# A change to a kernel

A Trainium2 kernel in raw Bass. Each change is traced through the code before it is run; then its result is given, and at the end why.

## The inputs

From the reference program:

~~~python
kernel_name = 'mk_recurrent_d1_jaxref_r8_fd75f4'
~~~

The reference program's inputs, by name, type and shape:

~~~text
L0_attn_hidden: float32 [2, 1024, 128]
L0_attn_norm1_w: float32 [128]
L0_attn_norm2_w: float32 [128]
L0_attn_g_wq: float32 [128, 128]
L0_attn_g_kv_down: float32 [128, 32]
L0_attn_g_k_up: float32 [32, 32]
L0_attn_g_v_up: float32 [32, 32]
L0_attn_g_wo: float32 [128, 128]
L0_attn_l_wq: float32 [128, 128]
L0_attn_l_wk: float32 [128, 32]
L0_attn_l_wv: float32 [128, 32]
L0_attn_l_wo: float32 [128, 128]
L0_ffn_router_weight: float32 [8, 128]
L0_ffn_router_bias: float32 [8]
L0_ffn_gate_up_proj: float32 [8, 512, 128]
L0_ffn_gate_up_proj_bias: float32 [8, 512]
L0_ffn_down_proj: float32 [8, 128, 256]
L0_ffn_down_proj_bias: float32 [8, 128]
~~~

## The kernel

This version passes the check below. Parts that the changes do not touch are left out, as marked.

~~~python
import concourse.bass as bass
from concourse import mybir
from contextlib import ExitStack
B, S, D = 2, 1024, 128
T = S // 128
H, KVH, HD = 16, 4, 8
J = H // KVH
WIN = 32
E, I = 8, 256
TOPK = 4
LIMIT, ALPHA = 7.0, 1.702
LN_EPS, RMS_EPS = 1e-5, 1e-6
HEADS = H + KVH
QK = HEADS * HD
PROJ = QK + KVH * HD
PARTS = 4
QKSCALE = 64.0
EXP_SCALE = 1.0 / (QKSCALE * QKSCALE * HD ** 0.5)
MAGIC = float(0x5F3759DF)
CH = 512
NCH = S // CH
IT = I // 128
WSCALE = 32.0
ACC = WSCALE * WSCALE
HU = NCH * E * IT
UNITS = [(b, t, kt) for b in range(B) for t in range(T) for kt in [t] + list(range(t))]
NU, NG = len(UNITS), len(UNITS) // B
ENDS = {u: UNITS[u][0] * T + UNITS[u][1] for u in range(NU) if u + 1 == NU or UNITS[u + 1][:2] != UNITS[u][:2]}
TURNS = {}
for end, tile in sorted(ENDS.items()):
    TURNS[max([end + 2] + [step + 2 for step in TURNS])] = tile
STAGES = [(b, ph) for ph in ("g", "l") for b in range(B)]
HT = T // 2
HH = HT * HEADS
LJ = 5 * T - 1
NQ, NR, NL = 11, 5, 5
NW = (4 * E + 2 * E) // 4
NGUW = E
def local_job(t, k):
    return 5 * t + k - (1 if t > 0 else 0)
def schedule():
    def spread(main, side):
        out, at = [], 0
        for i, m in enumerate(main):
            to = (i + 1) * len(side) // len(main)
            out += [m] + side[at:to]
            at = to
        return out
    def Q(qh, ks=range(NQ)):
        return [("Q", qh, k) for k in ks]
    def R(b):
        return [("R", b, k) for k in range(NR)]
    def G(lo, hi):
        return [("G", u) for u in range(lo, hi)]
    def result(b):
        return [("O", b * NCH + c) for c in range(NCH)]
    steps = []
    weights = [("W", n) for n in range(NW + 1)]
    steps += Q(0, range(3)) + spread(Q(0, range(3, NQ)), weights)
    steps += Q(1, range(2))
    steps += spread(G(-1, 9), Q(1, range(2, NQ)))
    steps += spread(G(9, NG), R(0) + Q(2) + Q(3))
    steps += spread(G(NG, NU), R(1) + Q(4) + Q(5))
    fills = []
    for n in range(B * HU + 2):
        fills += [("F", n, 0), ("F", n, 1)]
        g, r = divmod(n - 2, E * IT)
        if n >= 2 and r == E * IT - 1:
            fills += [("Y", g, 0), ("Y", g, 1)]
    local = [[("L", t, k) for k in range(NL)] for t in range(B * T + 1)]
    first = spread(sum(local[:T], []), Q(6) + Q(7))
    others = G(NU, NU + 4) + first + local[T] + result(0) + sum(local[T + 1:], [])
    steps += spread(fills, others)
    steps += result(B - 1)
    return steps
def gated_attention_moe_kernel(nc, hidden, n1, n2, g_wq, g_kvd, g_ku, g_vu, g_wo, l_wq, l_wk, l_wv, l_wo,
                               r_w, r_b, gu_w, gu_b, dn_w, dn_b, c32, c16, out):
    fp32, fp16, i32 = mybir.dt.float32, mybir.dt.float16, mybir.dt.int32
    ALU = mybir.AluOpType
    ACT = mybir.ActivationFunctionType
    AXX = mybir.AxisListType.X
    SCHEDULE = schedule()
    ctx = ExitStack()
    with ctx:
        def sb(name, shape, dt=fp32):
            return ctx.enter_context(nc.sbuf_tensor(name, shape, dt))
        def sem(name):
            return ctx.enter_context(nc.semaphore(name))
# ... lines 89 to 123 left out
        msq = sb("msq", [128, HH])
        rn = sb("rn", [128, HH])
        stk = sb("stk", [128, HH, PARTS, HD], fp16)
        qT = sb("qT", [128, B, T, J * 128], fp16)
        kz = sb("kz", [128, B, KVH, S], fp16)
        v = sb("v", [128, B, T, KVH, 32])
        P = sb("P", [128, 3, KVH * 512])
        Pp = sb("Pp", [128, 2, 512])
        oT = sb("oT", [128, 2, 512])
        on = sb("on", [128, 2, 128])
        onT = sb("onT", [128, 2, 128])
        rec = sb("rec", [128, 2, H])
        lg = sb("lg", [128, T, E])
        pair_gt = sb("pair_gt", [128, T * E * E])
        pair_eq = sb("pair_eq", [128, T * E * E])
        rank = sb("rank", [128, T * E])
        cw = sb("cw", [128, T, E])
        mx = sb("mx", [128, 2, T])
        wT = sb("wT", [E, B, S])
        wb = sb("wb", [128, E, CH])
        gate = sb("gate", [128, 2, CH])
        sig = sb("sig", [128, 2, CH])
        up = sb("up", [128, 2, CH])
        aw = sb("aw", [128, 2, CH])
        yT = sb("yT", [128, CH])
# ... lines 149 to 152 left out
        ps = ctx.enter_context(nc.psum_tensor("ps", [128, 4096], fp32))
        def bank(i, n=1):
            return ps[:, i * 512:(i + n) * 512]
        PAIR = [bank(0, 2), bank(4, 2)]
        OB = [bank(2), bank(6)]
        M = bank(3)
        SIDE = bank(7)
        LS, LO = bank(0), bank(2)
        RING = [bank(4), bank(5), bank(6)]
        Y = bank(7)
        def q_banks(qh):
            if qh == 0:
                return [bank(0), bank(1), bank(2), bank(3), bank(0), bank(1), bank(2)]
            return [SIDE if qh < 6 else bank(1)] * 7
        w_dram = nc.dram_tensor("combine_rows", [B, E, S], fp32, kind="Internal").ap()
# ... lines 168 to 192 left out
        s_qTs = sem("qT_written")
        s_lg = sem("logits_done")
        s_lgs = sem("logits_written")
        s_lx = sem("logits_shifted")
        s_le = sem("logits_exp")
        s_cw = sem("combine_done")
        s_wtp = sem("combine_transposed")
        s_wts = sem("wT_written")
        s_wst = sem("combine_stored")
# ... lines 202 to 220 left out
        s_gm = sem("gate_limited")
        s_th = sem("tanh_done")
# ... lines 223 to 235 left out
        def _(sp):
            def load_x(b, h):
                sp.dma_start(xs[:, b, h * HT:(h + 1) * HT, :],
                             hidden[b, h * HT * 128:(h + 1) * HT * 128, :].rearrange("(t p) d -> p t d", p=128)).then_inc(s_x[2 * b + h], 16)
            load_x(0, 0)
            for dst, src in ((kvd[:, :], g_kvd), (k32[:, :], c32), (kvu[:, 0:32], g_ku), (kvu[:, 32:64], g_vu),
                             (norm_w["g"][:, :], n1.rearrange("(p o) -> p o", o=1)), (wq_in["g"][:, :], g_wq),
                             (rw_in[:, :], r_w), (rb[:, :], r_b.rearrange("(o e) -> o e", o=1).to_broadcast([128, E]))):
                sp.dma_start(dst, src).then_inc(s_prep, 16)
            load_x(0, 1)
            for dst, src in ((gub_in[:, :], gu_b.rearrange("e (m j) -> (e m) j", j=128)), (dnb[:, :], dn_b),
                             (gu_in, gu_w.rearrange("e (m j) d -> j (e m) d", j=128)),
                             (dn_in, dn_w.rearrange("e d i -> d e i"))):
                sp.dma_start(dst, src).then_inc(s_ffn, 16)
            for dst, src in ((k16[:, :], c16), (norm_w["l"][:, :], n2.rearrange("(p o) -> p o", o=1)), (wo["g"][:, :], g_wo),
                             (wq_in["l"][:, :], l_wq), (wkv_in[:, 0:32], l_wk), (wkv_in[:, 32:64], l_wv), (wo["l"][:, :], l_wo)):
                sp.dma_start(dst, src).then_inc(s_att, 16)
            for b in range(1, B):
                for h in range(2):
                    load_x(b, h)
            for b in range(B):
                sp.wait_ge(s_wts, 2 * (b + 1))
                sp.dma_start(w_dram[b, :, :], wT[:, b, :]).then_inc(s_wst, 16)
            for g in range(B * NCH):
                b, c = divmod(g, NCH)
                sp.wait_ge(s_wst, 16 * (b + 1) if B == 1 else 16 * B)
                for half in range(2):
                    if g > 0:
                        sp.wait_ge(s_aw, (g - 1) * E * IT + (half + 1) * E * IT // 2)
                    es = slice(half * E // 2, (half + 1) * E // 2)
                    sp.dma_start(wb[:, es, :], w_dram[b, es, c * CH:(c + 1) * CH].rearrange("(o e) s -> o e s", o=1)
                                 .to_broadcast([128, E // 2, CH])).then_inc(s_wb[half], 16)
                done = [g - NCH, g - NCH + 1] if c == 0 and g > 0 else [g - 1, g] if g == B * NCH - 1 else []
                for r in done:
                    sp.wait_ge(s_out, r + 1)
                    rb_, rc = divmod(r, NCH)
                    sp.dma_start(out[rb_, rc * CH:(rc + 1) * CH, :].rearrange("(t p) d -> p t d", p=128),
                                 ys[:, rc * CH // 128:(rc + 1) * CH // 128, :]).then_inc(s_st, 16)
            sp.wait_ge(s_st, B * NCH * 16)
        @block.tensor
        def _(pe):
# ... lines 277 to 281 left out
            def weights(n):
# ... lines 283 to 286 left out
                if n >= NW:
                    return
                if n >= 3:
                    pe.wait_ge(s_te, n - 2)
                    if n - 3 < NGUW:
                        pe.wait_ge(s_tl, n - 2)
                for i in range(4):
                    m = 4 * n + i
                    src = gu_in[:, m, :] if m < 4 * E else dn_in[:, (m - 4 * E) // IT, ((m - 4 * E) % IT) * 128:((m - 4 * E) % IT + 1) * 128]
                    last = nc.tensor.transpose(RING[n % 3][:, i * 128:(i + 1) * 128], src, ident)
                last.then_inc(s_tp, 1)
            def qkv(qh, k):
                q, h = divmod(qh, 2)
                b, ph = STAGES[q]
                XT, PR0, PR1, LG, KT, QT0, QT1 = q_banks(qh)
                if k == 2:
                    if ph == "g":
                        pe.wait_ge(s_xn, qh + 1)
                    else:
                        pe.wait_ge(s_x1, b * T + (h + 1) * HT)
                    if qh > 0:
                        pe.wait_ge(s_qTs, 2 * qh)
                    if qh == 1:
                        pe.wait_ge(s_pe_, 6)
                    if qh in (4, 2):
                        pe.wait_ge(s_wts, qh)
                    if qh == 6:
                        pe.wait_ge(s_ex, 2 * NU)
                    for i in range(HT):
                        last = nc.tensor.transpose(XT[:, i * 128:(i + 1) * 128], x[:, b, h * HT + i, :], ident)
                    last.then_inc(s_xtp, 1)
                if k == 3 or k == 4:
                    i = k - 3
                    if k == 3:
                        pe.wait_ge(s_xts, qh + 1)
                        if qh == 0:
                            pe.wait_ge(s_pe_, 4)
                        if qh == 4:
                            pe.wait_ge(s_pe_, 7)
                    else:
                        pe.wait_ge(s_pev, 2 * qh + 1)
                    for j in range(2):
# ... lines 329 to 337 left out
                def turn(dst, t, head):
                    return nc.tensor.transpose(dst, stk[:, t * HEADS + head:t * HEADS + head + KVH, :, :].rearrange("p a b d -> p (a b d)"),
                                               k16[:, :])
                if k == 8:
# ... lines 342 to 347 left out
                if k == 9 or k == 10:
                    i = k - 9
                    if qh > 0:
                        pe.wait_ge(*((s_kTs, qh + 1) if i == 0 else (s_qTs, 2 * qh + 1)))
                    for a in range(2):
                        for j in range(J):
                            at = a * 512 + j * 128
                            last = turn((QT0, QT1)[i].bitcast(fp16)[:, at:at + 128], 2 * i + a, j * KVH)
                    last.then_inc(s_qt, 1)
            def router(b, k):
                if k >= 3:
                    i = k - 3
                    if i == 0:
                        pe.wait_ge(s_cw, b + 1)
                        pe.wait_ge(s_qTs, 4 * b + 4)
                    else:
                        pe.wait_ge(s_wts, 2 * b + 1)
                    for j in range(HT):
                        last = nc.tensor.transpose(SIDE[0:E, j * 128:(j + 1) * 128], cw[:, i * HT + j, :], ident)
                    last.then_inc(s_wtp, 1)
            def scores(u, part):
                b, t, kt = UNITS[u]
                if kt == t and t in (0, HT) and part == 0:
                    pe.wait_ge(s_kTs, 2 * b + 1 + t // HT)
                    pe.wait_ge(s_qTs, 2 * (2 * b + 1 + t // HT))
                if u == 0 and part == 1:
                    pe.wait_ge(s_te, NW)
                    pe.wait_ge(s_tl, NGUW)
                if u > 0:
                    pe.wait_ge(s_ex, 2 * u + part - 1)
                for c in (2 * part, 2 * part + 1):
                    last = nc.tensor.matmul(PAIR[part][:, (c % 2) * 512:(c % 2 + 1) * 512], kz[:, b, c, kt * 128:(kt + 1) * 128],
                                            qT[:, b, t, :], start=True, stop=True)
                last.then_inc(s_sc, 1)
# ... lines 382 to 394 left out
            def o_transpose(p):
                if p > 0:
                    pe.wait_ge(s_x1, p)
                pe.wait_ge(s_o, p + 1)
                for j in range(J):
                    last = nc.tensor.transpose(M[:, j * 128:(j + 1) * 128], oT[:, p % 2, j * 128:(j + 1) * 128], ident)
                last.then_inc(s_ot, 1)
            def on_transpose(p):
                pe.wait_ge(s_on, p + 1)
                nc.tensor.transpose(M[:, 0:128], on[:, p % 2, :], ident).then_inc(s_ont, 1)
            def project_out(p):
                pe.wait_ge(s_ons, p + 1)
                nc.tensor.matmul(M[:, 128:256], onT[:, p % 2, :], wo["g" if p < B * T else "l"][:, :], start=True, stop=True).then_inc(s_wo, 1)
            def global_step(u):
                if u - 2 in TURNS:
                    project_out(TURNS[u - 2])
                if u + 1 < NU:
                    scores(u + 1, 0)
                if u - 1 in TURNS:
                    on_transpose(TURNS[u - 1])
                if 0 <= u - 1 < NU:
                    pv(u - 1)
                if u in TURNS:
                    o_transpose(TURNS[u])
                if u + 1 < NU:
                    scores(u + 1, 1)
            def local_scores(lt, k):
                b, t = divmod(lt, T)
                n = b * LJ + local_job(t, k)
                if n == 0:
                    pe.wait_ge(s_ex, 2 * NU)
                else:
                    pe.wait_ge(s_lex, n)
                if k == 0 and t in (0, HT):
                    qh = 2 * (B + b) + t // HT
                    pe.wait_ge(s_kTs, qh + 1)
                    pe.wait_ge(s_qTs, 2 * qh + 2)
                if k < 4:
                    last = nc.tensor.matmul(LS, kz[:, b, k, t * 128:(t + 1) * 128], qT[:, b, t, :], start=True, stop=True)
# ... lines 434 to 439 left out
            def local_pv(lt):
                b, t = divmod(lt, T)
                pe.wait_ge(s_o, B * T + lt)
                pe.wait_ge(s_lmk, b * LJ + local_job(t, 4 if t else 3) + 1)
                for c in range(KVH):
                    last = nc.tensor.matmul(LO[32 * c:32 * c + 32, :], v[:, b, t, c, :], P[:, lt % 3, c * 512:(c + 1) * 512],
                                            start=True, stop=t == 0)
                if t > 0:
                    for c in range(KVH):
                        last = nc.tensor.matmul(LO[32 * c:32 * c + 32, :].rearrange("p (j q) -> p j q", q=128)[:, :, 0:WIN],
                                                v[:, b, t - 1, c, :], Pp[:, lt % 2, c * 128:(c + 1) * 128], start=False, stop=True)
                last.then_inc(s_lpv, 1)
# ... lines 452 to 464 left out
            def ffn(n, part):
                g, r = divmod(n, E * IT)
                e, i = divmod(r, IT)
                b, x0 = g // NCH, (g % NCH) * CH
                def hidden(quarter, m, done):
                    if m >= 3:
                        pe.wait_ge(s_gs if (m - 3) % 2 == 0 else s_us, (m - 3) // 2 + 1)
                    for w, src in ((guh, xh), (guh, xl), (gul, xh)):
                        last = nc.tensor.matmul(RING[m % 3], w[:, 4 * e + quarter, :], src[:, b, x0:x0 + CH],
                                                start=(w, src) == (guh, xh), stop=w is gul)
                    last.then_inc(done, 1)
                if n == 0 and part == 0:
                    pe.wait_ge(s_ex, 2 * NU)
                if n % HU == 0 and n < B * HU and part == 0:
                    pe.wait_ge(s_xl, 2 * b + 2)
                    pe.wait_ge(s_xh, 2 * b + 2)
                if n < B * HU and part == 0:
                    if n == 1:
                        pe.wait_ge(s_o, B * T)
                    hidden(i, 2 * n, s_g)
                if n < B * HU and part == 1:
                    hidden(IT + i, 2 * n + 1, s_u)
                if n >= 2 and part == 1:
                    g, r = divmod(n - 2, E * IT)
                    if r == 0 and g > 0:
                        pe.wait_ge(s_yd, g)
                    if n == 2:
                        pe.wait_ge(s_qTs, 12)
                    pe.wait_ge(s_aw, n - 1)
                    nc.tensor.matmul(Y, dnT[:, r, :], aw[:, n % 2, :], start=r == 0, stop=False).then_inc(s_dn, 1)
                    if r == E * IT - 1:
                        c = g % NCH
                        nc.tensor.matmul(Y, dnb[:, :], wT[:, g // NCH, c * CH:(c + 1) * CH], start=False, stop=True).then_inc(s_y, 1)
            def y_back(g, k):
                if k == 1:
                    pe.wait_ge(s_ys, g + 1)
                    for i in range(CH // 128):
                        last = nc.tensor.transpose(Y[:, i * 128:(i + 1) * 128], yT[:, i * 128:(i + 1) * 128], ident)
                    last.then_inc(s_yt, 1)
            steps = {"Q": qkv, "R": router, "G": global_step, "L": local_step, "F": ffn, "Y": y_back, "W": weights}
            for kind, *args in SCHEDULE:
                if kind in steps:
                    steps[kind](*args)
        @block.scalar
        def _(act):
            def weights(n):
                if n >= NW:
                    return
                act.wait_ge(s_tp, n + 1)
                if n < NGUW:
                    nc.scalar.activation(guh[:, 4 * n:4 * n + 4, :].rearrange("p a b -> p (a b)"), RING[n % 3], ACT.Copy,
                                         scale=WSCALE).then_inc(s_te, 1)
                else:
                    m = 4 * (n - NGUW)
                    nc.scalar.activation(dnT[:, m:m + 4, :].rearrange("p a b -> p (a b)"), RING[n % 3], ACT.Copy,
                                         scale=0.5).then_inc(s_te, 1)
            def qkv(qh, k):
                q, h = divmod(qh, 2)
                b, ph = STAGES[q]
                banks = q_banks(qh)
                if k == 2:
                    act.wait_ge(s_xtp, qh + 1)
                    if qh > 0:
                        act.wait_ge(s_prj, 2 * qh)
                        act.wait_ge(s_lg, min(qh, 2 * B))
                        act.wait_ge(s_xl, min(qh, 2 * B))
                    nc.scalar.activation(xT[:, :], banks[0], ACT.Copy).then_inc(s_xts, 1)
                if k == 3 and ph == "g":
                    act.wait_ge(s_xts, qh + 1)
                    nc.scalar.activation(xh[:, b, h * HT * 128:(h + 1) * HT * 128], xT[:, :], ACT.Copy, scale=WSCALE).then_inc(s_xh, 1)
                if k in (9, 10) and qh in (0, 6, 7):
                    i = k - 9
                    act.wait_ge(s_qt, 2 * qh + i + 1)
                    if qh == 6:
                        act.wait_ge(s_pv, NU)
                    t = h * HT + 2 * i
                    nc.scalar.activation(qT[:, b, t:t + 2, :].rearrange("p a b -> p (a b)"), banks[5 + i].bitcast(fp16),
                                         ACT.Copy).then_inc(s_qTs, 1)
            def router(b, k):
                if k == 1:
                    act.wait_ge(s_lx, b + 1)
                    if b > 0:
                        act.wait_ge(s_wts, 2 * b)
                    nc.scalar.activation(cw[:, :, :], lg[:, :, :], ACT.Exp).then_inc(s_le, 1)
            def global_step(u):
                if 0 <= u < NU:
                    for part in range(2):
                        act.wait_ge(s_sc, 2 * u + part + 1)
                        if part == 0 and u >= 3:
                            act.wait_ge(s_pv, u - 2)
                        nc.scalar.activation(P[:, u % 3, part * 1024:(part + 1) * 1024], PAIR[part], ACT.Exp,
                                             scale=EXP_SCALE).then_inc(s_ex, 1)
            def local_step(lt, k):
                if lt < B * T and (k < 4 or lt % T):
                    b, t = divmod(lt, T)
                    if lt == 0 and k == 0:
                        act.wait_ge(s_pv, NU)
                    if lt >= 3 and k == 0:
                        act.wait_ge(s_lpv, lt - 2)
                    act.wait_ge(s_lsc, b * LJ + local_job(t, k) + 1)
                    if k < 4:
                        nc.scalar.activation(P[:, lt % 3, k * 512:(k + 1) * 512], LS, ACT.Exp, scale=EXP_SCALE).then_inc(s_lex, 1)
                    else:
                        nc.scalar.activation(Pp[128 - WIN:128, lt % 2, :], LS[128 - WIN:128, :], ACT.Exp,
                                             scale=EXP_SCALE).then_inc(s_lex, 1)
                if lt > 0 and k == 1:
                    p = B * T + lt - 1
                    act.wait_ge(s_lpv, lt)
                    act.wait_ge(s_ot, p - 1)
                    nc.scalar.activation(oT[:, p % 2, :], LO, ACT.Copy).then_inc(s_o, 1)
            def ffn(n, part):
                if n >= B * HU:
                    return
                e, i = (n // IT) % E, n % IT
                if part == 0:
                    act.wait_ge(s_g, n + 1)
                    if n >= 2:
                        act.wait_ge(s_a, n - 1)
                    nc.scalar.activation(gate[:, n % 2, :], RING[(2 * n) % 3], ACT.Identity, scale=1.0 / ACC,
                                         bias=gub[:, e, i:i + 1]).then_inc(s_gs, 1)
                else:
                    act.wait_ge(s_gm, n + 1)
                    nc.scalar.activation(sig[:, n % 2, :], gate[:, n % 2, :], ACT.Tanh, scale=ALPHA / 2).then_inc(s_th, 1)
                    act.wait_ge(s_u, n + 1)
                    if n >= 2:
                        act.wait_ge(s_aw, n - 1)
                    nc.scalar.activation(up[:, n % 2, :], RING[(2 * n + 1) % 3], ACT.Identity, scale=1.0 / ACC,
                                         bias=gub[:, e, IT + i:IT + i + 1]).then_inc(s_us, 1)
            def y_back(g, k):
                if k == 0:
                    act.wait_ge(s_y, g + 1)
                    nc.scalar.activation(yT[:, :], Y, ACT.Copy).then_inc(s_ys, 1)
                else:
                    c = g % NCH
                    act.wait_ge(s_yt, g + 1)
                    if c == 0 and g > 0:
                        act.wait_ge(s_st, g * 16)
                    nc.scalar.activation(ys[:, c * CH // 128:(c + 1) * CH // 128, :].rearrange("p t d -> p (t d)"), Y, ACT.Tanh,
                                         scale=0.5).then_inc(s_yth, 1)
            steps = {"Q": qkv, "R": router, "G": global_step, "L": local_step, "F": ffn, "Y": y_back, "W": weights}
            for kind, *args in SCHEDULE:
                if kind in steps:
                    steps[kind](*args)
        @block.gpsimd
        def _(pool):
# ... lines 610 to 618 left out
            def qkv(qh, k):
                h, ph = qh % 2, STAGES[qh // 2][1]
                if k == 4:
                    pool.wait_ge(s_pev, 2 * qh + 2)
                    if qh > 0:
                        pool.wait_ge(s_stk, qh)
                    nc.gpsimd.tensor_tensor(sq[:, :, :], qk[:, :, :], qk[:, :, :], ALU.mult).then_inc(s_sq, 1)
                    heads = lambda a: a[:, :, :].rearrange("p (t h) d -> p t h d", t=HT)
                    cos = rope[ph][:, h * HT * HD:(h + 1) * HT * HD].rearrange("p (t o d) -> p t o d", t=HT, o=1) \
                        .to_broadcast([128, HT, HEADS, HD])
                    nc.gpsimd.tensor_tensor(heads(rot), heads(qk), cos, ALU.mult).then_inc(s_cos, 1)
            def global_step(u):
                if 0 <= u < NU and UNITS[u][1] == UNITS[u][2]:
                    for part in range(2):
                        pool.wait_ge(s_ex, 2 * u + part + 1)
                        p = P[:, u % 3, part * 1024:(part + 1) * 1024].rearrange("p (h q) -> p h q", q=128)
                        nc.gpsimd.affine_select(out=p, in_=p, compare_op=ALU.is_ge, fill=0.0, base=0,
                                                pattern=[[0, 8], [1, 128]], channel_multiplier=-1).then_inc(s_mk, 1)
            def local_step(lt, k):
                if lt < B * T and (k < 4 or lt % T):
                    b, t = divmod(lt, T)
                    pool.wait_ge(s_lex, b * LJ + local_job(t, k) + 1)
                    if k < 4:
                        p = P[:, lt % 3, k * 512:(k + 1) * 512].rearrange("p (h q) -> p h q", q=128)
                        nc.gpsimd.affine_select(out=p, in_=p, compare_op=ALU.is_ge, fill=0.0, base=0,
                                                pattern=[[0, J], [1, 128]], channel_multiplier=-1).then_inc(s_plink, 1)
                        pool.wait_ge(s_plink, 3 + 4 * lt + k)
                        nc.gpsimd.affine_select(out=p, in_=p, compare_op=ALU.is_ge, fill=0.0, base=WIN - 1,
                                                pattern=[[0, J], [-1, 128]], channel_multiplier=1).then_inc(s_lmk, 1)
                    else:
                        p = Pp[:, lt % 2, :].rearrange("p (h q) -> p h q", q=WIN)
                        nc.gpsimd.affine_select(out=p, in_=p, compare_op=ALU.is_ge, fill=0.0, base=WIN - 129,
                                                pattern=[[0, H], [-1, WIN]], channel_multiplier=1).then_inc(s_lmk, 1)
            def ffn(n, part):
                if part == 0 and 1 <= n <= B * HU:
                    m = n - 1
                    g, r = divmod(m, E * IT)
                    e = r // IT
                    if r % (E * IT // 2) == 0:
                        pool.wait_ge(s_wb[2 * r // (E * IT)], 16 * (g + 1))
                    pool.wait_ge(s_a, m + 1)
                    if m >= 2:
                        pool.wait_ge(s_dn, m - 1)
                    nc.gpsimd.tensor_tensor(aw[:, m % 2, :], up[:, m % 2, :], wb[:, e, :], ALU.mult).then_inc(s_aw, 1)
            steps = {"Q": qkv, "G": global_step, "L": local_step, "F": ffn}
            for kind, *args in SCHEDULE:
                if kind in steps:
                    steps[kind](*args)
        @block.vector
        def _(dve):
            linked = [0]
            def link(ins):
                ins.then_inc(s_link, 1)
                linked[0] += 1
                dve.wait_ge(s_link, linked[0])
            def rsqrt(y, x, n):
                t0, t1 = ntmp[:, 0, 0:n], ntmp[:, 1, 0:n]
                link(nc.vector.tensor_scalar(y.bitcast(i32), x.bitcast(i32), -0.5, MAGIC, ALU.mult, ALU.add))
                for _ in range(3):
                    link(nc.vector.scalar_tensor_tensor(t0, y, -0.5, y, ALU.mult, ALU.mult))
                    link(nc.vector.tensor_tensor(t1, t0, x, ALU.mult))
                    link(nc.vector.scalar_tensor_tensor(y, t1, 1.5, y, ALU.add, ALU.mult))
            def bcast(ap, n):
                m = ap.shape[1]
                return ap.rearrange("p (m o) -> p m o", o=1).to_broadcast([128, m, n])
            flat = lambda a: a[:, :, :].rearrange("p a d -> p (a d)")
            def projection_weights(ph):
                return nc.vector.tensor_scalar(wproj[ph][:, 0:H * HD].rearrange("p (j c d) -> p j c d", j=J, c=KVH),
                                               wq_in[ph][:, :].rearrange("p (c j d) -> p j c d", j=J, c=KVH),
                                               norm_w[ph][:, 0:1], None, ALU.mult)
            def weights(n):
                if n == 1:
                    dve.wait_ge(s_pw, 4)
                    bT = SIDE[:, 256:256 + 4 * E].rearrange("p (e m) -> p e m", m=4)
                    nc.vector.tensor_copy(gub[:, :, 0:IT], bT[:, :, 0:IT]).then_inc(s_pe_, 1)
                    nc.vector.tensor_scalar(gub[:, :, IT:2 * IT], bT[:, :, IT:2 * IT], 1.0, None, ALU.add).then_inc(s_pe_, 1)
                if 1 <= n <= NGUW:
                    m = n - 1
                    dve.wait_ge(s_te, m + 1)
                    nc.vector.scalar_tensor_tensor(gul[:, 4 * m:4 * m + 4, :].rearrange("p a b -> p (a b)"), RING[m % 3], WSCALE,
                                                   guh[:, 4 * m:4 * m + 4, :].rearrange("p a b -> p (a b)"), ALU.mult,
                                                   ALU.subtract).then_inc(s_tl, 1)
                if n == NW:
                    dve.wait_ge(s_att, 7 * 16)
# ... lines 703 to 705 left out
            def qkv(qh, k):
# ... lines 707 to 737 left out
                if k == 3 or k == 4:
# ... lines 739 to 741 left out
                    if ph == "l" and h == 0:
                        dve.wait_ge(s_pv, (b + 1) * NG)
                    dve.wait_ge(s_prj, 2 * qh + i + 1)
                    src = banks[1 + i][:, 0:2 * PROJ].rearrange("p (t n) -> p t n", t=2)
# ... lines 746 to 765 left out
                if k == 6:
                    dve.wait_ge(s_cos, qh + 1)
                    link(nc.vector.tensor_tensor(flat(rot), flat(rot), flat(rtmp), ALU.add))
                    link(nc.vector.tensor_tensor(rot[:, :, :], rot[:, :, :], bcast(rn[:, :], HD), ALU.mult))
                    if qh > 0:
                        dve.wait_ge(s_qt, 2 * qh)
                    link(nc.vector.tensor_copy(stk[:, :, 0, :], rot[:, :, :]))
                if k == 7:
                    link(nc.vector.tensor_tensor(stk[:, :, 3, :], rot[:, :, :], stk[:, :, 0, :], ALU.subtract))
                    st = stk[:, :, :, :].rearrange("p (t h) w d -> p t h w d", t=HT)
                    nc.vector.tensor_copy(st[:, :, 0:H, 1, :], st[:, :, 0:H, 0, :])
# ... lines 777 to 779 left out
                if k == 8:
                    dve.wait_ge(s_kt, qh + 1)
                    at = h * HT * 128
                    for c in range(KVH):
                        last = nc.vector.tensor_copy(kz[32 * c:32 * c + 32, b, c, at:at + HT * 128],
                                                     banks[4].bitcast(fp16)[32 * c:32 * c + 32, 0:HT * 128])
                    last.then_inc(s_kTs, 1)
                if k in (9, 10) and qh in (1, 2, 3, 4, 5):
                    i = k - 9
                    dve.wait_ge(s_qt, 2 * qh + i + 1)
                    t = h * HT + 2 * i
                    nc.vector.tensor_copy(qT[:, b, t:t + 2, :].rearrange("p a b -> p (a b)"), banks[5 + i].bitcast(fp16)).then_inc(s_qTs, 1)
                if ph == "g":
                    if k == 5:
                        dve.wait_ge(s_lg, qh + 1)
                        rbb = rb[:, :].rearrange("p (o e) -> p o e", o=1).to_broadcast([128, HT, E])
                        nc.vector.tensor_tensor(lg[:, h * HT:(h + 1) * HT, :], banks[3][:, 0:HT * E].rearrange("p (t e) -> p t e", e=E),
                                                rbb, ALU.add).then_inc(s_lgs, 1)
                    if k == (9 if qh == 0 else 4):
                        dve.wait_ge(s_xh, qh + 1)
                        at = slice(h * HT * 128, (h + 1) * HT * 128)
                        nc.vector.scalar_tensor_tensor(xl[:, b, at], xT[:, :], WSCALE, xh[:, b, at], ALU.mult, ALU.subtract).then_inc(s_xl, 1)
            def router(b, k):
                lgf = lg[:, :, :].rearrange("p t e -> p (t e)")
                gt, eq = pair_gt[:, :], pair_eq[:, :]
                if k == 0:
                    dve.wait_ge(s_lgs, 2 * b + 2)
                    mine = bcast(lgf, E).rearrange("p (t e) f -> p t e f", t=T)
                    other = lg[:, :, :].rearrange("p t (o e) -> p t o e", o=1).to_broadcast([128, T, E, E])
                    cube = lambda a: a.rearrange("p (t e f) -> p t e f", t=T, e=E)
                    nc.vector.tensor_tensor(cube(gt), other, mine, ALU.is_gt)
                    link(nc.vector.tensor_tensor(cube(eq), other, mine, ALU.is_equal))
                    link(nc.vector.tensor_reduce(mx[:, 0, :], lg[:, :, :], AXX, ALU.max))
                    nc.vector.tensor_tensor(lg[:, :, :], lg[:, :, :], bcast(mx[:, 0, :], E), ALU.subtract).then_inc(s_lx, 1)
                if k == 1:
                    before = earlier.rearrange("p (o e) -> p o e", o=1).to_broadcast([128, T, E * E])
                    rows = eq.rearrange("p (t e) -> p t e", t=T)
                    link(nc.vector.tensor_tensor(rows, rows, before, ALU.mult))
                    link(nc.vector.tensor_tensor(gt, gt, eq, ALU.add))
                    link(nc.vector.tensor_reduce(rank[:, :], gt.rearrange("p (a f) -> p a f", f=E), AXX, ALU.add))
                if k == 2:
                    dve.wait_ge(s_le, b + 1)
                    cwf = cw[:, :, :].rearrange("p t e -> p (t e)")
                    link(nc.vector.scalar_tensor_tensor(cwf, rank[:, :], TOPK - 0.5, cwf, ALU.is_lt, ALU.mult))
                    link(nc.vector.tensor_reduce(mx[:, 0, :], cw[:, :, :], AXX, ALU.add))
                    link(nc.vector.reciprocal(mx[:, 1, :], mx[:, 0, :]))
                    nc.vector.tensor_tensor(cw[:, :, :], cw[:, :, :], bcast(mx[:, 1, :], E), ALU.mult).then_inc(s_cw, 1)
                if k >= 3:
                    i = k - 3
                    dve.wait_ge(s_wtp, 2 * b + i + 1)
                    nc.vector.tensor_copy(wT[:, b, i * HT * 128:(i + 1) * HT * 128], SIDE[0:E, :]).then_inc(s_wts, 1)
            def o_normalise(p):
                dve.wait_ge(s_ot, p + 1)
                o = M.rearrange("p (j c d) -> p j c d", j=J, c=KVH)
                link(nc.vector.reciprocal(rec[:, p % 2, :].rearrange("p (j c) -> p j c", j=J), o[:, :, :, HD]))
                nc.vector.tensor_tensor(on[:, p % 2, :].rearrange("p (c j d) -> p j c d", c=KVH, j=J), o[:, :, :, 0:HD],
                                        rec[:, p % 2, :].rearrange("p (j c o) -> p j c o", j=J, o=1).to_broadcast([128, J, KVH, HD]),
                                        ALU.mult).then_inc(s_on, 1)
            def on_evacuate(p):
                dve.wait_ge(s_ont, p + 1)
                nc.vector.tensor_copy(onT[:, p % 2, :], M[:, 0:128]).then_inc(s_ons, 1)
            def residual(p):
                dve.wait_ge(s_wo, p + 1)
                xt = x[:, (p // T) % B, p % T, :]
                nc.vector.tensor_tensor(xt, M[:, 128:256], xt, ALU.add).then_inc(s_x1, 1)
            def global_step(u):
                if u - 2 in TURNS:
                    residual(TURNS[u - 2])
                if u - 1 in TURNS:
                    on_evacuate(TURNS[u - 1])
                if u in TURNS:
                    o_normalise(TURNS[u])
                if u - 1 in ENDS:
                    p = ENDS[u - 1]
                    dve.wait_ge(s_pv, u)
                    nc.vector.tensor_copy(oT[:, p % 2, :], OB[p % 2]).then_inc(s_o, 1)
            def local_step(lt, k):
                if lt > 0:
                    p = B * T + lt - 1
                    if k == 2:
                        o_normalise(p)
                    if k == 3:
                        on_evacuate(p)
                    if k == 4:
                        residual(p)
            def ffn(n, part):
                if 1 <= n <= B * HU and part == 0:
                    m = n - 1
                    dve.wait_ge(s_us, m + 1)
                    nc.vector.tensor_scalar(up[:, m % 2, :], up[:, m % 2, :], 1.0 + LIMIT, 1.0 - LIMIT, ALU.min, ALU.max)
                    dve.wait_ge(s_th, m + 1)
                    link(nc.vector.scalar_tensor_tensor(sig[:, m % 2, :], sig[:, m % 2, :], 1.0, gate[:, m % 2, :], ALU.add, ALU.mult))
                    nc.vector.tensor_tensor(up[:, m % 2, :], up[:, m % 2, :], sig[:, m % 2, :], ALU.mult).then_inc(s_a, 1)
                if n < B * HU and part == 0:
                    dve.wait_ge(s_gs, n + 1)
                    nc.vector.tensor_scalar(gate[:, n % 2, :], gate[:, n % 2, :], LIMIT, None, ALU.min).then_inc(s_gm, 1)
            def y_back(g, k):
                if k == 1:
                    c = g % NCH
                    dve.wait_ge(s_yth, g + 1)
                    y = ys[:, c * CH // 128:(c + 1) * CH // 128, :].rearrange("p t d -> p (t d)")
                    nc.vector.scalar_tensor_tensor(y, y, 1.0, Y, ALU.add, ALU.mult).then_inc(s_yd, 1)
            def result(g):
                b, c = divmod(g, NCH)
                ts = slice(c * CH // 128, (c + 1) * CH // 128)
                part = lambda a: a.rearrange("p t d -> p (t d)")
                y = part(ys[:, ts, :])
                dve.wait_ge(s_x1, (B + b) * T + (c + 1) * CH // 128)
                dve.wait_ge(s_yd, g + 1)
                link(nc.vector.scalar_tensor_tensor(y, y, 0.5, part(x[:, b, ts, :]), ALU.mult, ALU.mult))
                nc.vector.tensor_tensor(y, y, part(xs[:, b, ts, :]), ALU.add).then_inc(s_out, 1)
            dve.wait_ge(s_pw, 2)
            nc.vector.tensor_copy(kvdT[:, :], SIDE[0:32, 0:128]).then_inc(s_pe_, 1)
# ... lines 893 to 895 left out
            nc.vector.tensor_scalar(wproj["g"][:, H * HD:PROJ], SIDE[:, 128:192], norm_w["g"][:, 0:1], None, ALU.mult).then_inc(s_pe_, 1)
            steps = {"Q": qkv, "R": router, "G": global_step, "L": local_step, "F": ffn, "Y": y_back, "W": weights, "O": result}
            for kind, *args in SCHEDULE:
                if kind in steps:
                    steps[kind](*args)
_INS = ["L0_attn_hidden", "L0_attn_norm1_w", "L0_attn_norm2_w", "L0_attn_g_wq", "L0_attn_g_kv_down", "L0_attn_g_k_up",
# ... lines 902 to 904 left out
def _constants():
    import numpy as np
    f = np.float32
    parts = [np.eye(128, dtype=f), np.tile(np.tril(np.ones((E, E), f), -1).reshape(1, -1), (128, 1))]
    for base in (1000000.0, 10000.0):
        inv = (f(1.0) / f(base) ** (np.arange(0, HD, 2, dtype=f) / f(HD))).astype(f)
        ang = np.arange(S, dtype=f)[:, None] * inv[None, :]
        cos, sin = np.cos(ang), np.sin(ang)
        for a in (np.stack([cos, cos], -1), np.stack([-sin, sin], -1)):
            parts.append(a.reshape(T, 128, HD).transpose(1, 0, 2).reshape(128, T * HD).astype(f))
    return np.ascontiguousarray(np.concatenate(parts, 1)), np.eye(128, dtype=np.float16)
def kernel(**inputs):
# ... lines 917 to 923 left out
    for name, a in [(n, _np.ascontiguousarray(inputs[n])) for n in _INS] + [("const32", c32), ("const16", c16)]:
        arrays[f"in_{name}_dram"] = a
        args.append(nc.dram_tensor(f"in_{name}_dram", a.shape, _mybir.dt.from_np(a.dtype), kind="ExternalInput").ap())
    args.append(nc.dram_tensor("out_0_dram", (B, S, D), _mybir.dt.float32, kind="ExternalOutput").ap())
# ... lines 928 to 931 left out
~~~

## The check

Each version is built for the chip and then run in the instruction-level simulator with its race detector on. The run must end, and the outputs must be finite and agree with the reference within bounds. A version can fail by a data race, a semaphore race, a deadlock, NaN or inf, wrong values, a read of memory that it has not written, or a refusal by the build. The simulator fills memory that was never written with NaN and refuses most reads of bytes that still belong to an earlier tile.

## Change 1, to the kernel above

~~~diff
--- before.py
+++ after.py
@@ -58,9 +58,21 @@
     weights = [("W", n) for n in range(NW + 1)]
     steps += Q(0, range(3)) + spread(Q(0, range(3, NQ)), weights)
     steps += Q(1, range(2))
-    steps += spread(G(-1, 9), Q(1, range(2, NQ)))
-    steps += spread(G(9, NG), R(0) + Q(2) + Q(3))
-    steps += spread(G(NG, NU), R(1) + Q(4) + Q(5))
+    def side(qh, gap, after):
+        return [Q(qh, [k]) for k in range(2, 6)] + [gap[:1], Q(qh, [6, 7]) + gap[1:2], gap[2:], after] + [Q(qh, [k]) for k in (8, 9, 10)]
+    between = [[] for _ in range(NU + 1)]
+    def place(at, groups):
+        for i, group in enumerate(groups):
+            between[at + i] += group
+    place(0, side(1, [], Q(2, [0, 1])))
+    place(11, side(2, R(0)[:3], Q(3, [0, 1])))
+    place(22, side(3, [], []))
+    place(33, [R(0)[3:4], R(0)[4:]] + [Q(4, [0, 1])])
+    place(NG + 2, side(4, R(1)[:3], Q(5, [0, 1])))
+    place(NG + 14, side(5, [], []))
+    place(NG + 26, [R(1)[3:4], R(1)[4:]])
+    for u in range(-1, NU):
+        steps += [("G", u)] + between[u + 1]
     fills = []
     for n in range(B * HU + 2):
         fills += [("F", n, 0), ("F", n, 1)]
@@ -253,12 +265,12 @@
             for b in range(1, B):
                 for h in range(2):
                     load_x(b, h)
-            for b in range(B):
-                sp.wait_ge(s_wts, 2 * (b + 1))
-                sp.dma_start(w_dram[b, :, :], wT[:, b, :]).then_inc(s_wst, 16)
             for g in range(B * NCH):
                 b, c = divmod(g, NCH)
-                sp.wait_ge(s_wst, 16 * (b + 1) if B == 1 else 16 * B)
+                if c == 0:
+                    sp.wait_ge(s_wts, 2 * (b + 1))
+                    sp.dma_start(w_dram[b, :, :], wT[:, b, :]).then_inc(s_wst, 16)
+                    sp.wait_ge(s_wst, 16 * (b + 1))
                 for half in range(2):
                     if g > 0:
                         sp.wait_ge(s_aw, (g - 1) * E * IT + (half + 1) * E * IT // 2)
@@ -308,8 +320,8 @@
                         pe.wait_ge(s_qTs, 2 * qh)
                     if qh == 1:
                         pe.wait_ge(s_pe_, 6)
-                    if qh in (4, 2):
-                        pe.wait_ge(s_wts, qh)
+                    if qh == 4:
+                        pe.wait_ge(s_wts, 2)
                     if qh == 6:
                         pe.wait_ge(s_ex, 2 * NU)
                     for i in range(HT):
@@ -359,7 +371,7 @@
                     i = k - 3
                     if i == 0:
                         pe.wait_ge(s_cw, b + 1)
-                        pe.wait_ge(s_qTs, 4 * b + 4)
+                        pe.wait_ge(s_qTs, 8 + 4 * b)
                     else:
                         pe.wait_ge(s_wts, 2 * b + 1)
                     for j in range(HT):
@@ -490,6 +502,7 @@
                         pe.wait_ge(s_yd, g)
                     if n == 2:
                         pe.wait_ge(s_qTs, 12)
+                        pe.wait_ge(s_wts, 4)
                     pe.wait_ge(s_aw, n - 1)
                     nc.tensor.matmul(Y, dnT[:, r, :], aw[:, n % 2, :], start=r == 0, stop=False).then_inc(s_dn, 1)
                     if r == E * IT - 1:
@@ -573,9 +586,13 @@
                     act.wait_ge(s_ot, p - 1)
                     nc.scalar.activation(oT[:, p % 2, :], LO, ACT.Copy).then_inc(s_o, 1)
             def ffn(n, part):
+                e, i = (n // IT) % E, n % IT
+                if part == 0 and 1 <= n <= B * HU:
+                    m = n - 1
+                    act.wait_ge(s_gm, m + 1)
+                    nc.scalar.activation(sig[:, m % 2, :], gate[:, m % 2, :], ACT.Tanh, scale=ALPHA / 2).then_inc(s_th, 1)
                 if n >= B * HU:
                     return
-                e, i = (n // IT) % E, n % IT
                 if part == 0:
                     act.wait_ge(s_g, n + 1)
                     if n >= 2:
@@ -583,8 +600,6 @@
                     nc.scalar.activation(gate[:, n % 2, :], RING[(2 * n) % 3], ACT.Identity, scale=1.0 / ACC,
                                          bias=gub[:, e, i:i + 1]).then_inc(s_gs, 1)
                 else:
-                    act.wait_ge(s_gm, n + 1)
-                    nc.scalar.activation(sig[:, n % 2, :], gate[:, n % 2, :], ACT.Tanh, scale=ALPHA / 2).then_inc(s_th, 1)
                     act.wait_ge(s_u, n + 1)
                     if n >= 2:
                         act.wait_ge(s_aw, n - 1)
@@ -650,7 +665,7 @@
                         nc.gpsimd.affine_select(out=p, in_=p, compare_op=ALU.is_ge, fill=0.0, base=WIN - 129,
                                                 pattern=[[0, H], [-1, WIN]], channel_multiplier=1).then_inc(s_lmk, 1)
             def ffn(n, part):
-                if part == 0 and 1 <= n <= B * HU:
+                if part == 1 and 1 <= n <= B * HU:
                     m = n - 1
                     g, r = divmod(m, E * IT)
                     e = r // IT
@@ -870,7 +885,7 @@
                     dve.wait_ge(s_th, m + 1)
                     link(nc.vector.scalar_tensor_tensor(sig[:, m % 2, :], sig[:, m % 2, :], 1.0, gate[:, m % 2, :], ALU.add, ALU.mult))
                     nc.vector.tensor_tensor(up[:, m % 2, :], up[:, m % 2, :], sig[:, m % 2, :], ALU.mult).then_inc(s_a, 1)
-                if n < B * HU and part == 0:
+                if n < B * HU and part == 1:
                     dve.wait_ge(s_gs, n + 1)
                     nc.vector.tensor_scalar(gate[:, n % 2, :], gate[:, n % 2, :], LIMIT, None, ALU.min).then_inc(s_gm, 1)
             def y_back(g, k):
~~~

### Trace

1. Inventory, in diff order.
- `schedule()`: `spread` of `G` with `Q(1)`..`Q(5)`, `R(0)`, `R(1)` becomes fixed slots `between[0..72]`, emitted after `G(u)` at index u+1. It moves work on xT, qk, stk, lg, cw, SIDE and their semaphores.
- sync: the `w_dram` store moves into the g loop at c == 0 (wT, s_wts, s_wst).
- PE `qkv`: the s_wts wait at qh == 2 goes, and the one at qh == 4 stays at 2.
- PE `router`: the s_qTs wait becomes 8 + 4b.
- PE `ffn`: n == 2 adds `s_wts, 4` (bank 7).
- ACT `ffn`: Tanh for m = n-1 moves to the next part 0 (sig, gate, s_gm, s_th).
- Pool `ffn`: part 0 becomes part 1 (aw, up, wb).
- DVE `ffn`: the gate min moves from part 0 to part 1 (s_gs, s_gm).
- Partly left out: kernel, local_scores, local_step, qkv, weights.

2. Slots by hand. NG = 36, NU = 72. `side` gives 11 groups: k2, k3, k4, k5, gap[:1], k6+k7+gap[1:2], gap[2:], after, k8, k9, k10.
- Side 1 takes 0..10, side 2 takes 11..21, side 3 takes 22..32, R(0) k3, k4 take 33 and 34, and Q(4,[0,1]) takes 35.
- Side 4 takes 38..48, side 5 takes 50..60, and R(1) k3, k4 take 62 and 63.
- The highest index is 63 of 73, so there is no overrun. Each Q and R step appears once.

3. Can a local-stage Q step wait on a residual that comes later? Turns fall at 2, 4, 7, 11, 16, 22, 29, 37 for batch 0, and residuals two steps later. Tiles 0..3 are done by G(13), before Q(4,[0,1]) after G(34). Tile 7 is done in G(39), before Q(5,[0,1]) after G(44). PE asks s_x1 for 4 at qh 4 and 8 at qh 5, and both are reachable. The k 0 and 1 bodies are left out.

4. SIDE (bank 7). PE `router(0,3)` sits at slot 33, after Q(3) k10 at 32, and waits `s_qTs` 8, which qh 0..3 supply. Q(4) k2 waits `s_wts` 2. `router(1,3)` waits 12, supplied by qh 4 and 5, whose last step is slot 60. The removed wait at qh 2 guarded SIDE against router(0) transposes that now come later. The first Y matmul waits `s_wts` 4. SIDE closes.

5. Are lg and the router still in order? lg is one buffer, `sb("lg", [128, T, E])`, with no batch dimension.
- `STAGES` is (0,g), (1,g), (0,l), (1,l), so qh 0 and 1 are batch 0, and qh 2 is batch 1, phase g, h = 0.
- Before: R(0) stood wholly before Q(2).
- After: side(2, R(0)[:3], ...) at 11 puts Q2 k5 at slot 14 and R(0,0) at slot 15.
- DVE at Q2 k5 runs `nc.vector.tensor_tensor(lg[:, h * HT:(h + 1) * HT, :], ...)` with h = 0, writing tiles 0..3 and raising s_lgs from 2 to 3.
- DVE at R(0,0) then compares and reduces all 8 tiles of lg as batch 0's logits. Tiles 0..3 now belong to batch 1.

6. What separates that write from the read? `router(0,0)` starts with `dve.wait_ge(s_lgs, 2 * b + 2)`, which is 2. Qh 0 and qh 1 already met it, so it does not cover the third increment. Between slots 14 and 15 stands G(14). On DVE, u-2 = 12, u-1 = 13 and u = 14 are not in TURNS, and 13 is not in ENDS (0, 2, 5, 9, 14, ...), so it issues nothing. In `qkv` the lg write stands after the k 6 to 10 blocks, and the block after it runs at k 4 for qh 2. It is therefore the last DVE instruction of Q2 k5.

7. The next DVE instruction is thus `nc.vector.tensor_tensor(cube(gt), other, mine, ALU.is_gt)`, reading lg right behind its write. The Trainium skill's VectorE page states that the DRAIN does not make a same-engine read-after-write safe and that a semaphore removes the stale read. This kernel's own `link` supplies such waits elsewhere. In the old order `s_lgs` 2 covered exactly the second half's write, whereas here the needed value is 3. The read is unordered with the write on every schedule.

8. Do R(0) k1 and k2 mix with other writes? ACT Exp waits s_lx 1 and DVE waits s_le 1 at slot 17. Q3 k5 writes lg at slot 25, later. R(1) k0 is at slot 42, after Q3 and inside side 4, whose phase l writes no lg. Its wait of 4 equals the full count. Only R(0) is hit.

9. Does the DRAM path hold? At g = 0 sync waits s_wts 2, stores batch 0, waits s_wst 16 and loads wb. At g = 2 it waits 4, stores batch 1 and waits 32. Each load follows its store's full completion count, so this closes.

10. FFN, n = 0: ACT writes gate (s_gs 1), and DVE part 1 applies the min (s_gm 1). For n = 1 part 0, ACT waits s_gm 1 and runs Tanh (s_th 1), then writes gate slot 1; DVE waits s_us 1 and s_th 1 and raises s_a to 1. Pool in part 1 waits s_a 1 and raises s_aw to 1. For n = 2, ACT Tanh of m = 1 writes sig slot 1, then waits s_a 1 before gate slot 0, and part 1 waits s_aw 1 before up slot 0.
- Middle trip, m = 8: Tanh rewrites sig slot 0, last read for m = 6 at s_a 7. ACT waited for s_a 7 at n = 8 part 0, so it is ordered.
- Last trip, n = 32: Tanh for m = 31 comes before the `return`, DVE part 0 runs, Pool part 1 raises s_aw to 32, and PE at n = 33 waits 32. No cycle shows.

11. Weighing. Two faults come from one move. The lg read at R(0,0) is not ordered after the Q2 k5 write, and batch 0's combine weights for tiles 0..3 come from batch 1's logits, which would give finite wrong outputs. The unordered read is met during the run, before outputs can be compared. The forecast is a data race on lg on the vector engine, with wrong values as the alternative if same-engine pairs escape the detector.

Verdict before the run: it fails with a data race (chance of passing: 3 in 100).

### Result

The version deadlocked.

~~~text
DeadlockException: Deadlock detected!
simulate(): machine quiescent with 19 timeline(s) still parked — deadlock:
  core 0 I-2772: parked on SemWait { wait: SyncWait { sync_type: semaphore, id: 139, ant_name: Some("scores_done"), wait_mode: sem_ge_imm, wait_value: Some(21), wait_reg: None }, receive_overhead_ns: 4 }
  core 0 I-389: parked on SemWait { wait: SyncWait { sync_type: semaphore, id: 128, ant_name: Some("qT_written"), wait_mode: sem_ge_imm, wait_value: Some(4), wait_reg: None }, receive_overhead_ns: 12 }
  core 0 I-3908: parked on SemWait { wait: SyncWait { sync_type: semaphore, id: 140, ant_name: Some("exp_done"), wait_mode: sem_ge_imm, wait_value: Some(21), wait_reg: None }, receive_overhead_ns: 35 }
  core 0 I-4828: parked on SemWait { wait: SyncWait { sync_type: semaphore, id: 127, ant_name: Some("q_transposed"), wait_mode: sem_ge_imm, wait_value: Some(4), wait_reg: None }, receive_overhead_ns: 7 }
[cut]
~~~

## Trying a fix

The cut message parks on `s_qTs` 4, `s_qt` 4, `scores_done` 21 and `exp_done` 21. In `G(9)`, PE calls `scores(10, 0)`; unit 10 is the diagonal of tile 4, which needs `s_qTs` 4. DVE supplies that count at Q1 k10, after `s_qt` 4 from PE's own Q1 k10. `place(0, side(1, ...))` puts that step in slot 10, behind `G(9)`. ACT and Pool await unit 10 behind it. The old spread finished Q1 before `G(9)`. A repair must end side 1 by slot 9; dropping its two empty groups ends it at slot 8, without moving other sides. Sides 2 and 3 already precede `G(35)` and `G(45)`. Steps 5 to 7 found a second placement fault, on `lg`: R(0) k0 to k2 must precede Q2 k5 at slot 14.

~~~diff
--- before.py
+++ after.py
@@ -65,6 +65,7 @@
         for i, group in enumerate(groups):
             between[at + i] += group
-    place(0, side(1, [], Q(2, [0, 1])))
-    place(11, side(2, R(0)[:3], Q(3, [0, 1])))
+    place(0, [group for group in side(1, [], Q(2, [0, 1])) if group])
+    place(9, [R(0)[:1], R(0)[1:2], R(0)[2:3]])
+    place(11, side(2, [], Q(3, [0, 1])))
     place(22, side(3, [], []))
     place(33, [R(0)[3:4], R(0)[4:]] + [Q(4, [0, 1])])
~~~

Q1 k10 now stands after `G(7)`, so PE reaches `s_qTs` 4 in `G(9)`. R(0) k0 to k2 take slots 9 to 11, and DVE's wait for `s_le` 1 orders the Exp read of `lg` before Q2 k5 rewrites it. Each step still occurs once. Q2 k0 and k1 move from slot 7 to 5; their left-out bodies may share scratch memory or hide a semaphore race. The printed waits close, so a pass is likely. Chance of passing: 84 in 100.

The patched version passed the check.

The pass confirms that side 1, ended early enough, clears the deadlock; the patched version was not run on a chip. The patch cures the fault. It gives up the slots of R(0) k 0 to 2 inside side 2. The cause says they "must precede Q2 k5"; a batch dimension on `lg` would also serve. The run did not test the `lg` line alone, so it does not prove that it was needed.

## Why change 1 failed

The deciding rule comes from the code: instructions of one stream sit behind its unmet wait, and PE here waited on work queued behind the wait. Before the change, the emission order of `schedule()` was the protection: all of Q(1) was emitted ahead of the step that consumes it. A chip would hang too, since every increment of `s_qTs` that is still due stands behind these waits; the Trainium skill's hang page names unsatisfiable waits as a usual cause.

The trace in hindsight. The miss lies in step 2, as an omission; its slot numbers are right. It placed side 1 in slots "0..10" and checked only that "there is no overrun" and that each step appears once. It never asked which `G` consumes Q(1). Step 3 asked the reverse question, whether Q steps wait on later residuals. No step visited the wait in `scores`; its condition `t in (0, HT)`, issued one step early by `scores(u + 1, 0)`, sets the deadline.

Steps 5 to 7 describe a second fault that the code supports. It was not reached, because PE stops in `G(9)`, before slots 14 and 15. Step 11's ranking therefore failed, as it never looked for an earlier stop. The patched version does not have this fault, because R(0) k 0 to 2 now stand in slots 9 to 11, ahead of the write that batch 1 makes to `lg`.

Two smaller statements are false, though neither caused the deadlock. Step 1 says that the `s_wts` wait at qh == 4 "stays at 2", but the old line `pe.wait_ge(s_wts, qh)` asked for 4 there and the change lowers it to 2. Step 10 takes n = 32 as the last trip, but `HU` is 32 and the bound is `B * HU` = 64, so the `return` is reached at n = 64 with m = 63, Pool ends at s_aw 64, and PE waits for 64 at n = 65.

To carry over. When a hand-placed schedule moves producer steps between consumer steps on one in-order queue, find for each waited count the last step on that queue that supplies it, directly or through another engine, and check that it is emitted before the consumer, including a consumer that issues one unit ahead.
